# Raw five-engine DLRM tower: gathers, one-hot lookups, pairwise products and the dense layers under hand-written semaphores

A Trainium2 kernel in raw Bass, reviewed for correctness before it was run.

## The reference

~~~python
import numpy as np
import jax
import jax.numpy as jnp
def _softmax(x, axis=-1):
    return jax.nn.softmax(x, axis=axis)
def _gelu(x):
    return jax.nn.gelu(x, approximate=True)
def _silu(x):
    return jax.nn.silu(x)
def _sigmoid(x):
    return jax.nn.sigmoid(x)
def _layernorm(x, axis=-1, eps=1e-05):
    m = jnp.mean(x, axis=axis, keepdims=True)
    v = jnp.var(x, axis=axis, keepdims=True)
    return (x - m) / jnp.sqrt(v + eps)
def _scatter_add(tgt, idx, src, axis=0):
    return tgt.at[idx].add(src)
def _segment_sum(src, seg, n):
    return jax.ops.segment_sum(src, seg, n)
kernel_name = 'mk_dlrm_tower_d1_rec_r8_9054e4'
def setup_inputs(seed: int=0):
    np.random.seed(seed)
    _w = jnp.asarray
    def _rec_inputs():
        import jax
        import jax.numpy as jnp
        _tk = jax.random.key(seed)
        ids = jnp.stack([jax.random.randint(jax.random.fold_in(_tk, 200 + f), (2048,), 0, v, jnp.int32) for f, v in enumerate([125000, 1250, 1250, 1000, 1250, 12500, 1000, 12500, 1250, 1000, 1000, 1000, 1000, 1000, 1000, 1250, 12500, 1250, 1250, 12500, 12500, 1000, 1250, 1000, 1250, 12500])], axis=1)
        tbl_0 = 0.05 * jax.random.normal(jax.random.fold_in(_tk, 500 + 0), (125000, 128), jnp.float32)
        tbl_1 = 0.05 * jax.random.normal(jax.random.fold_in(_tk, 500 + 1), (1250, 128), jnp.float32)
        tbl_2 = 0.05 * jax.random.normal(jax.random.fold_in(_tk, 500 + 2), (1250, 128), jnp.float32)
        tbl_3 = 0.05 * jax.random.normal(jax.random.fold_in(_tk, 500 + 3), (1000, 128), jnp.float32)
        tbl_4 = 0.05 * jax.random.normal(jax.random.fold_in(_tk, 500 + 4), (1250, 128), jnp.float32)
        tbl_5 = 0.05 * jax.random.normal(jax.random.fold_in(_tk, 500 + 5), (12500, 128), jnp.float32)
        tbl_6 = 0.05 * jax.random.normal(jax.random.fold_in(_tk, 500 + 6), (1000, 128), jnp.float32)
        tbl_7 = 0.05 * jax.random.normal(jax.random.fold_in(_tk, 500 + 7), (12500, 128), jnp.float32)
        tbl_8 = 0.05 * jax.random.normal(jax.random.fold_in(_tk, 500 + 8), (1250, 128), jnp.float32)
        tbl_9 = 0.05 * jax.random.normal(jax.random.fold_in(_tk, 500 + 9), (1000, 128), jnp.float32)
        tbl_10 = 0.05 * jax.random.normal(jax.random.fold_in(_tk, 500 + 10), (1000, 128), jnp.float32)
        tbl_11 = 0.05 * jax.random.normal(jax.random.fold_in(_tk, 500 + 11), (1000, 128), jnp.float32)
        tbl_12 = 0.05 * jax.random.normal(jax.random.fold_in(_tk, 500 + 12), (1000, 128), jnp.float32)
        tbl_13 = 0.05 * jax.random.normal(jax.random.fold_in(_tk, 500 + 13), (1000, 128), jnp.float32)
        tbl_14 = 0.05 * jax.random.normal(jax.random.fold_in(_tk, 500 + 14), (1000, 128), jnp.float32)
        tbl_15 = 0.05 * jax.random.normal(jax.random.fold_in(_tk, 500 + 15), (1250, 128), jnp.float32)
        tbl_16 = 0.05 * jax.random.normal(jax.random.fold_in(_tk, 500 + 16), (12500, 128), jnp.float32)
        tbl_17 = 0.05 * jax.random.normal(jax.random.fold_in(_tk, 500 + 17), (1250, 128), jnp.float32)
        tbl_18 = 0.05 * jax.random.normal(jax.random.fold_in(_tk, 500 + 18), (1250, 128), jnp.float32)
        tbl_19 = 0.05 * jax.random.normal(jax.random.fold_in(_tk, 500 + 19), (12500, 128), jnp.float32)
        tbl_20 = 0.05 * jax.random.normal(jax.random.fold_in(_tk, 500 + 20), (12500, 128), jnp.float32)
        tbl_21 = 0.05 * jax.random.normal(jax.random.fold_in(_tk, 500 + 21), (1000, 128), jnp.float32)
        tbl_22 = 0.05 * jax.random.normal(jax.random.fold_in(_tk, 500 + 22), (1250, 128), jnp.float32)
        tbl_23 = 0.05 * jax.random.normal(jax.random.fold_in(_tk, 500 + 23), (1000, 128), jnp.float32)
        tbl_24 = 0.05 * jax.random.normal(jax.random.fold_in(_tk, 500 + 24), (1250, 128), jnp.float32)
        tbl_25 = 0.05 * jax.random.normal(jax.random.fold_in(_tk, 500 + 25), (12500, 128), jnp.float32)
        _rk = jax.random.fold_in(_tk, 7)
        r_bottom_output = -0.000520686 + 1.00062 * jax.random.normal(jax.random.fold_in(_rk, 101), (2048, 128), jnp.float32)
        W_top1 = 0.0456912 * jax.random.normal(jax.random.fold_in(_tk, 801), (479, 512), jnp.float32)
        W_top2 = 0.0441942 * jax.random.normal(jax.random.fold_in(_tk, 802), (512, 256), jnp.float32)
        W_top3 = 0.0625 * jax.random.normal(jax.random.fold_in(_tk, 803), (256, 1), jnp.float32)
        b_top1 = jnp.zeros((512,), jnp.float32)
        b_top2 = jnp.zeros((256,), jnp.float32)
        return (r_bottom_output, ids, tbl_0, tbl_1, tbl_2, tbl_3, tbl_4, tbl_5, tbl_6, tbl_7, tbl_8, tbl_9, tbl_10, tbl_11, tbl_12, tbl_13, tbl_14, tbl_15, tbl_16, tbl_17, tbl_18, tbl_19, tbl_20, tbl_21, tbl_22, tbl_23, tbl_24, tbl_25, W_top1, b_top1, W_top2, b_top2, W_top3)
    r_bottom_output, ids, tbl_0, tbl_1, tbl_2, tbl_3, tbl_4, tbl_5, tbl_6, tbl_7, tbl_8, tbl_9, tbl_10, tbl_11, tbl_12, tbl_13, tbl_14, tbl_15, tbl_16, tbl_17, tbl_18, tbl_19, tbl_20, tbl_21, tbl_22, tbl_23, tbl_24, tbl_25, W_top1, b_top1, W_top2, b_top2, W_top3 = _rec_inputs()
    def _L0_rec_setup():
        import jax, jax.numpy as jnp
        import numpy as np
        NUM_FEATURES = 27
        _TRIU_I, _TRIU_J = np.triu_indices(NUM_FEATURES, k=1)
        key = jax.random.key(seed)
        k1, k2 = jax.random.split(key)
        bottom_output = jax.random.normal(k1, (2048, 128), dtype=jnp.float32)
        embeddings = jax.random.normal(k2, (2048, 26, 128), dtype=jnp.float32)
        return {'bottom_output': bottom_output, 'embeddings': embeddings}
    _L0_rec_all = _L0_rec_setup()
    _L0_rec_in = {k: v for k, v in _L0_rec_all.items() if k in ()}
    del _L0_rec_all
    return {'r_bottom_output': r_bottom_output, 'ids': ids, 'tbl_0': tbl_0, 'tbl_1': tbl_1, 'tbl_2': tbl_2, 'tbl_3': tbl_3, 'tbl_4': tbl_4, 'tbl_5': tbl_5, 'tbl_6': tbl_6, 'tbl_7': tbl_7, 'tbl_8': tbl_8, 'tbl_9': tbl_9, 'tbl_10': tbl_10, 'tbl_11': tbl_11, 'tbl_12': tbl_12, 'tbl_13': tbl_13, 'tbl_14': tbl_14, 'tbl_15': tbl_15, 'tbl_16': tbl_16, 'tbl_17': tbl_17, 'tbl_18': tbl_18, 'tbl_19': tbl_19, 'tbl_20': tbl_20, 'tbl_21': tbl_21, 'tbl_22': tbl_22, 'tbl_23': tbl_23, 'tbl_24': tbl_24, 'tbl_25': tbl_25, 'W_top1': W_top1, 'b_top1': b_top1, 'W_top2': W_top2, 'b_top2': b_top2, 'W_top3': W_top3}
def reference(r_bottom_output, ids, tbl_0, tbl_1, tbl_2, tbl_3, tbl_4, tbl_5, tbl_6, tbl_7, tbl_8, tbl_9, tbl_10, tbl_11, tbl_12, tbl_13, tbl_14, tbl_15, tbl_16, tbl_17, tbl_18, tbl_19, tbl_20, tbl_21, tbl_22, tbl_23, tbl_24, tbl_25, W_top1, b_top1, W_top2, b_top2, W_top3):
    import jax
    import jax.numpy as jnp
    def _L0_rec_ref(bottom_output, embeddings):
        import jax, jax.numpy as jnp
        import numpy as np
        NUM_FEATURES = 27
        _TRIU_I, _TRIU_J = np.triu_indices(NUM_FEATURES, k=1)
        all_emb = jnp.concatenate([bottom_output[:, None, :], embeddings], axis=1)
        gram = jnp.einsum('bfd,bgd->bfg', all_emb, all_emb)
        return gram[:, _TRIU_I, _TRIU_J]
    e = jnp.stack([tbl_0[ids[:, 0]], tbl_1[ids[:, 1]], tbl_2[ids[:, 2]], tbl_3[ids[:, 3]], tbl_4[ids[:, 4]], tbl_5[ids[:, 5]], tbl_6[ids[:, 6]], tbl_7[ids[:, 7]], tbl_8[ids[:, 8]], tbl_9[ids[:, 9]], tbl_10[ids[:, 10]], tbl_11[ids[:, 11]], tbl_12[ids[:, 12]], tbl_13[ids[:, 13]], tbl_14[ids[:, 14]], tbl_15[ids[:, 15]], tbl_16[ids[:, 16]], tbl_17[ids[:, 17]], tbl_18[ids[:, 18]], tbl_19[ids[:, 19]], tbl_20[ids[:, 20]], tbl_21[ids[:, 21]], tbl_22[ids[:, 22]], tbl_23[ids[:, 23]], tbl_24[ids[:, 24]], tbl_25[ids[:, 25]]], axis=1)
    z = _L0_rec_ref(r_bottom_output, e)
    z = z.reshape(z.shape[0], -1)
    h = jnp.concatenate([z, r_bottom_output], axis=1)
    h = jnp.maximum(h @ W_top1 + b_top1, 0.0)
    h = jnp.maximum(h @ W_top2 + b_top2, 0.0)
    y = h @ W_top3
    return y
_drawn_inputs = setup_inputs
def setup_inputs(seed=0):
    import zlib
    import numpy as np
    out = dict(_drawn_inputs(seed))
    spreads = {'b_top1': (0.0, 0.1), 'b_top2': (0.0, 0.1)}
    factors = {}
    for name, (base, spread) in spreads.items():
        noise = np.random.default_rng([zlib.crc32(name.encode()), seed]).standard_normal(out[name].shape)
        drawn = base * np.exp(spread * noise) if base else spread * noise
        out[name] = jnp.asarray(drawn.astype(out[name].dtype))
    for name, factor in factors.items():
        out[name] = (out[name] * factor).astype(out[name].dtype)
    return out
~~~

## The kernel

A first version; none has passed the check yet.

The kernel runs the whole tower on one core in eight blocks of 256 rows. It gathers 21 tables by indirect DMA and looks up five 1000-row tables with one-hot float32r matmuls on a high/low split of each table. Four samples share one 128×112 gram product, and the diagonal blocks are laid out so that layer 1 contracts the pairs in seven rounds with reordered weights. Every engine runs its own loop, the dense layers of block i-1 overlap the transposes of block i, and semaphore targets are linear in the block index.

~~~python
import numpy as np
import concourse.bass as bass
from concourse import mybir
from contextlib import ExitStack
P = 128
DIM = 128
TABLES = 26
BATCH = 2048
HALF = 128
BLOCK = 2 * HALF
BLOCKS = BATCH // BLOCK
TILES = BATCH // HALF
ONE_HOT_TABLES = [3, 6, 9, 10, 11]
GATHERED_TABLES = [t for t in range(TABLES) if t not in ONE_HOT_TABLES]
SLOT_FEATURE = [0] + [t + 1 for t in GATHERED_TABLES + ONE_HOT_TABLES]
FEATURES = len(SLOT_FEATURE)
SLOTS = 32
ROUNDS = 7
COLS = 4 * ROUNDS
PAIRS = FEATURES * (FEATURES - 1) // 2
N1, N2 = 512, 256
def tower(nc, x_d, ids_d, tables_d, w1_pairs_d, w1_x_d, b1_d, w2_d, b2_d, w3_d, y_d):
    f32, f32r, f16, i32 = (mybir.dt.float32, mybir.dt.float32r, mybir.dt.float16, mybir.dt.int32)
    ALU = mybir.AluOpType
    ACT = mybir.ActivationFunctionType
    GATHERED = len(GATHERED_TABLES)
    ONE_HOT = len(ONE_HOT_TABLES)
    VOCAB = tables_d[ONE_HOT_TABLES[0]].shape[0]
    CHUNKS = 8
    VP = VOCAB // CHUNKS
    HOT_BUFS = 3
    TURNED = 1 + GATHERED
    GROUPS = (TURNED + 3) // 4
    group_slots = [list(range(4 * g, min(4 * g + 4, TURNED))) for g in range(GROUPS)]
    K1 = N1 // P
    K2 = N2 // P
    SET = 32
    SETS = BLOCK // SET
    ID_BANKS = (ONE_HOT + 1) // 2
    uses, bank_uses = {}, [0, 0]
    def use(key, bank):
        uses[key] = (bank, bank_uses[bank])
        bank_uses[bank] += 1
    for h in range(2):
        for g in range(GROUPS):
            use(("turned", h, g), g % 2)
    for k in range(ONE_HOT):
        use(("hot", k), k % 2)
    ctx = ExitStack()
    with ctx:
        def sb(name, shape, dt):
            return ctx.enter_context(nc.sbuf_tensor(name, shape, dt))
        def pb(name, shape, dt=f32):
            return ctx.enter_context(nc.psum_tensor(name, shape, dt))
        def sem(name):
            return ctx.enter_context(nc.semaphore(name))
        ids_now = sb("ids_now", [P, 2, TABLES], i32)
        ids_all = sb("ids_all", [P, TILES, TABLES], i32)
        ids_hot = sb("ids_hot", [P, TILES, ONE_HOT], f16)
        rows = sb("rows", [P, 2, GATHERED, DIM], f32)
        x_rows = sb("x_rows", [P, 2, DIM], f32)
        feat = sb("feat", [P, BLOCK, SLOTS], f32)
        x_t = sb("x_t", [P, BLOCK], f32)
        pairs = sb("pairs", [P, ROUNDS, BLOCK], f32)
        table_raw = sb("table_raw", [VP, 2, CHUNKS * DIM], f32)
        table_hi = sb("table_hi", [VP, ONE_HOT, CHUNKS * DIM], f32r)
        table_lo = sb("table_lo", [VP, ONE_HOT, CHUNKS * DIM], f32r)
        row_ids_i = sb("row_ids_i", [P, CHUNKS], i32)
        row_ids = sb("row_ids", [P, CHUNKS], f32)
        ids_wide = sb("ids_wide", [VP, ONE_HOT, BLOCK], f32)
        hot = sb("hot", [VP, HOT_BUFS, CHUNKS, BLOCK], f32r)
        w1_pairs = sb("w1_pairs", [P, ROUNDS, N1], f32)
        w1_x = sb("w1_x", [P, N1], f32)
        w2 = sb("w2", [P, K1, N2], f32)
        w3 = sb("w3", [P, K2], f32)
        b1 = sb("b1", [P, K1], f32)
        b2 = sb("b2", [P, K2], f32)
        h1 = sb("h1", [P, K1, BLOCK], f32)
        h2 = sb("h2", [P, K2, BLOCK], f32)
        y_cols = sb("y_cols", [P, TILES], f32)
        y_rows = sb("y_rows", [TILES, P], f32)
        ident = sb("ident", [P, P], f32)
        ident16 = sb("ident16", [P, P], f16)
        feat_bank = [pb(f"feat_bank{n}", [P, 4, HALF]) for n in range(2)]
        gram_bank = [pb(f"gram_bank{n}", [P, 2, 512]) for n in range(2)]
        dense_bank = [pb(f"dense_bank{n}", [P, 2, BLOCK]) for n in range(2)]
        ids_all_in = sem("ids_all_in")
        ids_now_in = [sem(f"ids_now_in{h}") for h in range(2)]
        x_in = [sem(f"x_in{h}") for h in range(2)]
        gathered = [[sem(f"gathered{h}_{g}") for g in range(GROUPS)] for h in range(2)]
        weights_in = sem("weights_in")
        table_in = [sem(f"table_in{n}") for n in range(2)]
        table_hi_done = sem("table_hi_done")
        table_lo_done = sem("table_lo_done")
        passed = [sem("passed_pool"), sem("passed_sp")]
        pool_set = sem("pool_set")
        consts = sem("consts")
        iota_done = sem("iota_done")
        ident_done = sem("ident_done")
        feat_full = [sem(f"feat_full{n}") for n in range(2)]
        feat_out = [sem(f"feat_out{n}") for n in range(2)]
        wide_full = sem("wide_full")
        wide_out = sem("wide_out")
        hot_made = sem("hot_made")
        gram_full = sem("gram_full")
        pairs_act = sem("pairs_act")
        pairs_dve = sem("pairs_dve")
        x_t_done = sem("x_t_done")
        h1_full = sem("h1_full")
        h1_done = sem("h1_done")
        h2_full = sem("h2_full")
        h2_done = sem("h2_done")
        y_full = sem("y_full")
        y_done = sem("y_done")
        y_turned = sem("y_turned")
        y_ready = sem("y_ready")
        y_out = sem("y_out")
        block = ctx.enter_context(nc.Block())
        def ids_half(i, h):
            return ids_d.rearrange("(t p) f -> t p f", p=P)[bass.ds(2 * i + h, 1), :, :].rearrange("t p f -> (t p) f")
        def x_half(i, h):
            return x_d.rearrange("(t p) f -> t p f", p=P)[bass.ds(2 * i + h, 1), :, :].rearrange("t p f -> (t p) f")
        def wait_turned(eng, i, h, g):
            bank, before = uses[("turned", h, g)]
            eng.wait_ge(feat_full[bank], i * bank_uses[bank] + (before + 1))
            eng.sem_inc(passed[eng is nc.sync], 1)
        @block.sync
        def _(sp):
            for h in range(2):
                sp.dma_start(ids_now[:, h, :], ids_half(0, h)).then_inc(ids_now_in[h], 16)
            sp.dma_start(ids_all[:, :, :], ids_d.rearrange("(t p) f -> p t f", p=P)).then_inc(ids_all_in, 16)
            for h in range(2):
                sp.dma_start(x_rows[:, h, :], x_half(0, h)).then_inc(x_in[h], 16)
            for k, t in enumerate(ONE_HOT_TABLES):
                if k >= 2:
                    sp.wait_ge(table_lo_done, k - 1)
                sp.dma_start(table_raw[:, k % 2, :], tables_d[t].rearrange("(p c) d -> p (c d)", c=CHUNKS))\
                  .then_inc(table_in[k % 2], 16)
            sp.dma_start(w1_pairs[:, :, :], w1_pairs_d).then_inc(weights_in, 16)
            sp.dma_start(w1_x[:, :], w1_x_d).then_inc(weights_in, 16)
            sp.dma_start(w2[:, :, :], w2_d.rearrange("(k p) n -> p k n", p=P)).then_inc(weights_in, 16)
            sp.dma_start(b1[:, :], b1_d).then_inc(weights_in, 16)
            sp.dma_start(b2[:, :], b2_d).then_inc(weights_in, 16)
            sp.dma_start(w3[:, :], w3_d).then_inc(weights_in, 16)
            with sp.Fori(1, BLOCKS) as i:
                for h in range(2):
                    wait_turned(sp, i - 1, h, GROUPS - 2)
                    wait_turned(sp, i - 1, h, GROUPS - 1)
                    sp.dma_start(x_rows[:, h, :], x_half(i, h)).then_inc(x_in[h], 16)
                    sp.dma_start(ids_now[:, h, :], ids_half(i, h)).then_inc(ids_now_in[h], 16)
            sp.wait_ge(y_ready, 1)
            sp.dma_start(y_d.rearrange("(t p) o -> t (p o)", p=P), y_rows[:, :]).then_inc(y_out, 16)
            sp.wait_ge(y_out, 16)
        @block.gpsimd
        def _(pool):
            pool.memset(ident[:, :], 0.0).then_inc(pool_set, 1)
            pool.iota(row_ids_i[:, :], pattern=[[1, CHUNKS]], base=0, channel_multiplier=CHUNKS).then_inc(iota_done, 1)
            pool.wait_ge(pool_set, 1)
            pool.affine_select(out=ident[:, :], in_=ident[:, :], compare_op=ALU.not_equal, fill=1.0,
                               base=0, pattern=[[-1, P]], channel_multiplier=1).then_inc(ident_done, 1)
            def gathers(i, h, first):
                if not first:
                    pool.wait_ge(ids_now_in[h], 16 * (i + 1))
                    pool.sem_inc(passed[0], 1)
                else:
                    pool.wait_ge(ids_now_in[h], 16)
                for g, slots in enumerate(group_slots):
                    if not first:
                        wait_turned(pool, i - 1, h, g)
                    for s in slots:
                        if s == 0:
                            continue
                        t = GATHERED_TABLES[s - 1]
                        pool.indirect_dma_start(
                            out=rows[:, h, s - 1, :], out_offset=None, in_=tables_d[t],
                            in_offset=bass.IndirectOffsetOnAxis(ap=ids_now[:, h, t:t + 1], axis=0),
                        ).then_inc(gathered[h][g], 16)
            for h in range(2):
                gathers(0, h, True)
            with pool.Fori(1, BLOCKS) as i:
                for h in range(2):
                    gathers(i, h, False)
        def group_view(bank, n):
            return feat_bank[bank][:, 0:n, :].rearrange("p f b -> p b f")
        def gram_part(which, s, j):
            v = gram_bank[which][32 * s:32 * s + 32, :, 0:16 * COLS].rearrange(
                "p k (q u c) -> p k q u c", u=4, c=COLS)
            return v[:, :, :, s, ROUNDS * j:ROUNDS * (j + 1)]
        def pairs_part(n, s, j):
            v = pairs[32 * j:32 * j + 32, :, n * SET:(n + 1) * SET].rearrange(
                "p r (k q u) -> p k q u r", k=2, u=4)
            return v[:, :, :, s, :]
        @block.scalar
        def _(act):
            for k in range(ONE_HOT):
                act.wait_ge(table_in[k % 2], 16 * (k // 2 + 1))
                act.activation(table_hi[:, k, :], table_raw[:, k % 2, :], ACT.Copy).then_inc(table_hi_done, 1)
            act.wait_ge(weights_in, 6 * 16)
            def features_out(i, key, out, in_):
                bank, before = uses[key]
                act.wait_ge(feat_full[bank], i * bank_uses[bank] + (before + 1))
                act.activation(out, in_, ACT.Copy).then_inc(feat_out[bank], 1)
            def turned_out(i, h):
                for g, slots in enumerate(group_slots):
                    if g % 2 == 0:
                        features_out(i, ("turned", h, g), feat[:, h * HALF:(h + 1) * HALF, slots[0]:slots[-1] + 1],
                                     group_view(0, len(slots)))
            def dense(i):
                for c in range(K1):
                    act.wait_ge(h1_full, i * K1 + (c + 1))
                    act.activation(h1[:, c, :], dense_bank[c % 2][:, 0, :], ACT.Relu,
                                   bias=b1[:, c:c + 1]).then_inc(h1_done, 1)
                for c in range(K2):
                    act.wait_ge(h2_full, i * K2 + (c + 1))
                    act.activation(h2[:, c, :], dense_bank[c % 2][:, 0, :], ACT.Relu,
                                   bias=b2[:, c:c + 1]).then_inc(h2_done, 1)
            def out_column(i):
                act.wait_ge(y_full, i + 1)
                act.activation(y_cols[:, bass.ds(2 * i, 2)], dense_bank[0][:, 1, 0:2], ACT.Copy).then_inc(y_done, 1)
            def body(i, first):
                turned_out(i, 0)
                if not first:
                    dense(i - 1)
                turned_out(i, 1)
                if not first:
                    out_column(i - 1)
                for k in range(0, ONE_HOT, 2):
                    features_out(i, ("hot", k), feat[:, :, TURNED + k:TURNED + k + 1],
                                 feat_bank[0][:, 0:2, :].rearrange("p f b -> p (f b)").unsqueeze(2))
                for n in range(SETS):
                    act.wait_ge(gram_full, i * SETS + (n + 1))
                    for s in range(2):
                        for j in range(4):
                            last = act.activation(pairs_part(n, s, j), gram_part(n % 2, s, j), ACT.Copy)
                    last.then_inc(pairs_act, 1)
            body(0, True)
            with act.Fori(1, BLOCKS) as i:
                body(i, False)
            dense(BLOCKS - 1)
            out_column(BLOCKS - 1)
        @block.vector
        def _(dve):
            dve.memset(feat[:, :, FEATURES:SLOTS], 0.0).then_inc(consts, 1)
            dve.wait_ge(iota_done, 1)
            dve.tensor_copy(row_ids[:, :], row_ids_i[:, :]).then_inc(consts, 1)
            dve.wait_ge(ident_done, 1)
            dve.tensor_copy(ident16[:, :], ident[:, :]).then_inc(consts, 1)
            dve.wait_ge(ids_all_in, 16)
            for k, t in enumerate(ONE_HOT_TABLES):
                dve.tensor_copy(ids_hot[:, :, k:k + 1], ids_all[:, :, t:t + 1]).then_inc(consts, 1)
            dve.wait_ge(consts, 3 + ONE_HOT)
            def split_low(k):
                dve.wait_ge(table_hi_done, k + 1)
                dve.tensor_tensor(table_lo[:, k, :], table_raw[:, k % 2, :], table_hi[:, k, :].bitcast(f32),
                                  ALU.subtract).then_inc(table_lo_done, 1)
            def features_out(i, key, out, in_):
                bank, before = uses[key]
                dve.wait_ge(feat_full[bank], i * bank_uses[bank] + (before + 1))
                dve.tensor_copy(out, in_).then_inc(feat_out[bank], 1)
            def turned_out(i, h):
                for g, slots in enumerate(group_slots):
                    if g % 2 == 1:
                        features_out(i, ("turned", h, g), feat[:, h * HALF:(h + 1) * HALF, slots[0]:slots[-1] + 1],
                                     group_view(1, len(slots)))
            def ids_out(i, u):
                n = min(2, ONE_HOT - 2 * u)
                dve.wait_ge(wide_full, i * ID_BANKS + (u + 1))
                dve.tensor_copy(ids_wide[:, 2 * u:2 * u + n, :], dense_bank[u % 2][0:VP, 0:n, :]).then_inc(wide_out, 1)
            def make_hot(i, k, first):
                if k >= HOT_BUFS:
                    bank, before = uses[("hot", k - HOT_BUFS)]
                    dve.wait_ge(feat_full[bank], i * bank_uses[bank] + (before + 1))
                elif not first:
                    for last_k in (ONE_HOT - 2, ONE_HOT - 1):
                        bank, before = uses[("hot", last_k)]
                        dve.wait_ge(feat_full[bank], (i - 1) * bank_uses[bank] + (before + 1))
                for c in range(CHUNKS):
                    last = dve.tensor_scalar(hot[:, k % HOT_BUFS, c, :],
                                             ids_wide[:, k, :], row_ids[0:VP, c:c + 1], None, ALU.is_equal)
                last.then_inc(hot_made, 1)
            def body(i, first):
                for u in range(min(2, ID_BANKS)):
                    ids_out(i, u)
                turned_out(i, 0)
                for u in range(2, ID_BANKS):
                    ids_out(i, u)
                dve.wait_ge(wide_out, (i + 1) * ID_BANKS)
                for k in range(HOT_BUFS):
                    make_hot(i, k, first)
                turned_out(i, 1)
                for k in range(HOT_BUFS, ONE_HOT):
                    make_hot(i, k, first)
                for k in range(1, ONE_HOT, 2):
                    features_out(i, ("hot", k), feat[:, :, TURNED + k:TURNED + k + 1],
                                 feat_bank[1][:, 0:2, :].rearrange("p f b -> p (f b)").unsqueeze(2))
                bank, before = uses[("turned", 1, 0)]
                dve.wait_ge(feat_out[bank], i * bank_uses[bank] + (before + 1))
                if not first:
                    dve.wait_ge(h1_full, i * K1)
                dve.tensor_copy(x_t[:, :].unsqueeze(2), feat[:, :, 0:1]).then_inc(x_t_done, 1)
                for n in range(SETS):
                    dve.wait_ge(gram_full, i * SETS + (n + 1))
                    for s in range(2, 4):
                        for j in range(4):
                            last = dve.tensor_copy(pairs_part(n, s, j), gram_part(n % 2, s, j))
                    last.then_inc(pairs_dve, 1)
            for k in range(ONE_HOT):
                split_low(k)
            body(0, True)
            with dve.Fori(1, BLOCKS) as i:
                body(i, False)
            dve.wait_ge(y_turned, 1)
            dve.tensor_copy(y_rows[:, :], feat_bank[0][0:TILES, 0, :]).then_inc(y_ready, 1)
        @block.tensor
        def _(pe):
            def start_use(i, key, first):
                bank, before = uses[key]
                if not (first and before == 0):
                    pe.wait_ge(feat_out[bank], i * bank_uses[bank] + before)
                return bank
            def spread_ids(i, u):
                for n in range(min(2, ONE_HOT - 2 * u)):
                    k = 2 * u + n
                    for h in range(2):
                        mm = pe.matmul(dense_bank[u % 2][0:VP, n, h * HALF:(h + 1) * HALF],
                                       ids_hot[:, bass.ds(2 * i + h, 1), k:k + 1].rearrange("p t k -> p (t k)").to_broadcast([P, VP]),
                                       ident16[:, :], start=True, stop=True)
                mm.then_inc(wide_full, 1)
            def turn(i, h, first):
                for g, slots in enumerate(group_slots):
                    if g == 0:
                        pe.wait_ge(x_in[h], 16 * (i + 1))
                    pe.wait_ge(gathered[h][g], 16 * len([s for s in slots if s]) * (i + 1))
                    bank = start_use(i, ("turned", h, g), first)
                    for n, s in enumerate(slots):
                        src = x_rows[:, h, :] if s == 0 else rows[:, h, s - 1, :]
                        mm = pe.transpose(feat_bank[bank][:, n, :], src, ident[:, :])
                    mm.then_inc(feat_full[bank], 1)
            def one_hot(i, k, first):
                pe.wait_ge(hot_made, i * ONE_HOT + (k + 1))
                if first:
                    pe.wait_ge(table_lo_done, k + 1)
                bank = start_use(i, ("hot", k), first)
                out = feat_bank[bank][:, 0:2, :].rearrange("p f b -> p (f b)")
                n = 0
                for part in (table_hi, table_lo):
                    for c in range(CHUNKS):
                        mm = pe.matmul(out, part[:, k, c * DIM:(c + 1) * DIM], hot[:, k % HOT_BUFS, c, :],
                                       start=(n == 0), stop=(n == 2 * CHUNKS - 1))
                        n += 1
                mm.then_inc(feat_full[bank], 1)
            def products(i, n, first):
                if not (first and n < 2):
                    pe.wait_ge(pairs_act, i * SETS + (n - 1))
                    pe.wait_ge(pairs_dve, i * SETS + (n - 1))
                for q in range(SET // 4):
                    b = n * SET + 4 * q
                    mm = pe.matmul(gram_bank[n % 2][:, q // 4, (q % 4) * 4 * COLS:(q % 4 + 1) * 4 * COLS],
                                   feat[:, b:b + 4, :], feat[:, b:b + 4, 0:COLS], start=True, stop=True)
                mm.then_inc(gram_full, 1)
            def layer1(i, c):
                if c >= 2:
                    pe.wait_ge(h1_done, i * K1 + (c - 1))
                pe.matmul(dense_bank[c % 2][:, 0, :], w1_x[:, c * P:(c + 1) * P], x_t[:, :], start=True, stop=False)
                for r in range(ROUNDS):
                    mm = pe.matmul(dense_bank[c % 2][:, 0, :], w1_pairs[:, r, c * P:(c + 1) * P], pairs[:, r, :],
                                   start=False, stop=(r == ROUNDS - 1))
                mm.then_inc(h1_full, 1)
            def layer2(i, c):
                pe.wait_ge(h1_done, (i + 1) * K1)
                for k in range(K1):
                    mm = pe.matmul(dense_bank[c][:, 0, :], w2[:, k, c * P:(c + 1) * P], h1[:, k, :],
                                   start=(k == 0), stop=(k == K1 - 1))
                mm.then_inc(h2_full, 1)
            def layer3(i):
                pe.wait_ge(h2_done, (i + 1) * K2)
                for h in range(2):
                    for k in range(K2):
                        mm = pe.matmul(dense_bank[0][:, 1, h:h + 1], h2[:, k, h * HALF:(h + 1) * HALF], w3[:, k:k + 1],
                                       start=(k == 0), stop=(k == K2 - 1))
                mm.then_inc(y_full, 1)
            def dense(i):
                pe.wait_ge(x_t_done, i + 1)
                pe.wait_ge(pairs_act, (i + 1) * SETS)
                pe.wait_ge(pairs_dve, (i + 1) * SETS)
                for c in range(K1):
                    layer1(i, c)
                for c in range(K2):
                    layer2(i, c)
            def body(i, first):
                for u in range(min(2, ID_BANKS)):
                    spread_ids(i, u)
                turn(i, 0, first)
                for u in range(2, ID_BANKS):
                    pe.wait_ge(wide_out, i * ID_BANKS + (u - 1))
                    spread_ids(i, u)
                pe.wait_ge(wide_out, (i + 1) * ID_BANKS)
                if not first:
                    dense(i - 1)
                turn(i, 1, first)
                if not first:
                    layer3(i - 1)
                for k in range(ONE_HOT):
                    one_hot(i, k, first)
                for bank in range(2):
                    pe.wait_ge(feat_out[bank], (i + 1) * bank_uses[bank])
                for n in range(SETS):
                    products(i, n, first)
                if not first:
                    pe.wait_ge(y_done, i)
            pe.wait_ge(consts, 3 + ONE_HOT)
            pe.wait_ge(ident_done, 1)
            body(0, True)
            pe.wait_ge(weights_in, 6 * 16)
            with pe.Fori(1, BLOCKS) as i:
                body(i, False)
            dense(BLOCKS - 1)
            layer3(BLOCKS - 1)
            pe.wait_ge(y_done, BLOCKS)
            pe.transpose(feat_bank[0][0:TILES, 0, :], y_cols[:, :], ident[:, :]).then_inc(y_turned, 1)
def pair_row(f, g):
    return f * FEATURES - f * (f + 1) // 2 + (g - f - 1)
def paired_weights(w1):
    out = np.zeros((P, ROUNDS, N1), w1.dtype)
    for b in range(FEATURES):
        for a in range(b):
            f, g = sorted((SLOT_FEATURE[a], SLOT_FEATURE[b]))
            out[32 * (b // ROUNDS) + a, b % ROUNDS] = w1[pair_row(f, g)]
    return out
def kernel(**inputs):
    import concourse.bacc as bacc
    from concourse.bass_utils import run_bass_kernel_spmd
    w1 = np.asarray(inputs["W_top1"])
    arrays = {
        "in_x": np.asarray(inputs["r_bottom_output"]),
        "in_ids": np.asarray(inputs["ids"]),
        "in_w1_pairs": paired_weights(w1),
        "in_w1_x": np.ascontiguousarray(w1[PAIRS:]),
        "in_b1": np.ascontiguousarray(np.asarray(inputs["b_top1"]).reshape(N1 // P, P).T),
        "in_w2": np.asarray(inputs["W_top2"]),
        "in_b2": np.ascontiguousarray(np.asarray(inputs["b_top2"]).reshape(N2 // P, P).T),
        "in_w3": np.ascontiguousarray(np.asarray(inputs["W_top3"]).reshape(N2 // P, P).T),
    }
    for t in range(TABLES):
        arrays[f"in_tbl_{t}"] = np.asarray(inputs[f"tbl_{t}"])
    nc = bacc.Bacc("TRN2", target_bir_lowering=False, num_devices=1)
    d = {n: nc.dram_tensor(n, a.shape, mybir.dt.from_np(a.dtype), kind="ExternalInput").ap() for n, a in arrays.items()}
    y = nc.dram_tensor("out_y", (BATCH, 1), mybir.dt.float32, kind="ExternalOutput").ap()
    tower(nc, d["in_x"], d["in_ids"], [d[f"in_tbl_{t}"] for t in range(TABLES)], d["in_w1_pairs"], d["in_w1_x"],
          d["in_b1"], d["in_w2"], d["in_b2"], d["in_w3"], y)
    r = run_bass_kernel_spmd(nc, [arrays], core_ids=[0])
    return r.results[0]["out_y"]
~~~

## The check

The check is the build for the chip, then a run in the instruction-level simulator with its race detector on. The run must end, and the outputs must be finite and agree with the reference within bounds. The ways it can end:

A. it passes
B. a data race: two accesses to the same memory (SBUF, PSUM or DRAM) that nothing orders, a PSUM bank conflict among them
C. a semaphore race: a wait that different increments can meet, or an increment or clear that is not ordered with a wait and can change what the wait sees
D. deadlock or hang: instructions wait on each other for ever, whether the build finds the cycle, the simulator stops, or the run times out
E. NaN or inf turns up in an output or on the way
F. wrong values: finite, but they differ from the reference by more than the check allows
G. a read of memory that was never written or still holds another tile's data, or an access out of bounds
H. the build refuses the kernel: no space, an operand or instruction that the hardware rules do not allow, or a check of the builder such as low-precision accumulation
I. the chip stops the program with an error

## The review, before the run

**Feature banks.** `uses` gives bank 0 nine uses per block and bank 1 eight. Only PE increments `feat_full`. ACT alone increments `feat_out[0]` and DVE alone `feat_out[1]`, each in PE's order. `start_use` waits for `i * bank_uses[bank] + before`, so a bank is rewritten only after its last copy. Safe.

**Dense banks.** These are shared by the id spread and all three layers.
- `spread_ids(i, 2)` reuses bank 0 after `wide_out >= 3i+1`.
- `dense(i-1)` starts after `wide_out >= 3(i+1)`.
- Layer 1 with c=2 and c=3 waits for `h1_done` at 4i+1 and 4i+2; layer 2 waits for all four.
- Layer 3 waits for both `h2_done`.
- `pe.wait_ge(y_done, i)` closes the body before the next spread.

**Gram banks.** Step n waits for `i * SETS + (n - 1)` on both pair semaphores, which is exactly the use two steps earlier. At n=0 of a later block it is 8i-1, step 6 of the block before. ACT reads partitions 0–63 and DVE 64–127 of the same banks at once. The Trainium skill's PSUM page separates engines by bank and 32-partition quadrant, so this is legal, but it depends on the checker using that granularity.

**`feat` and `x_t`.** Block i+1 writes `feat` only after `feat_full` from PE, which follows `products(i)`. DVE's read of column 0 precedes its gram copies; `products(i, 2)` needs `pairs_dve >= 8i+1`, so that read is also ordered before ACT's next write. `x_t` is rewritten after `h1_full >= 4i`. Columns 27–31 are zeroed, and PE waits for `consts` at 8 = 3+5.

**`hot`.** Slots 0 and 1 were last used by k=3 and k=4; both `feat_full` targets are awaited. Slot 2 (k=2) is covered by PE order. For k=3 and 4, the wait is on use k-3.

**DMA buffers.** Pool rewrites a group of `rows` only after that group's `feat_full` of the previous block. SP rewrites `ids_now` and `x_rows` after groups 4 and 5, by which time PE has awaited every gather of that half. The `gathered` target is 16 times the number of gathers, so no partial count can satisfy it. `weights_in` is awaited at its full 96. `table_raw` reloads after `table_lo_done >= k-1`. Nothing waits on `passed`.

**Deadlock.** `one_hot(3)` needs DVE's copy of hot 1, which follows `make_hot(4)`, which needs only `one_hot(1)`. ACT's dense work follows `turned_out(i, 0)`, matching PE's order. `out_column` waits for `layer3`, which PE issues before the one-hots. No cycle found.

**Layout.** Gram column `(q%4)*112 + u*28 + c` matches `gram_part`, and destination `16k+4q+u` matches the batch index. `pairs[32j+a, r]` holds column 7j+r, as `paired_weights` assumes. `pair_row` is the upper-triangle order, and rows 351–478 are the 128 x rows. Row number 8p+c matches both the table load and the iota.

**Numerics.** Ids below 1000 are exact in fp16. The float32r operands are written as float32r, and high plus low recovers nearly full precision. Repeated `start=True` in one bank clears bits, not data, as the PSUM page states, and no two accumulations are open in one bank together.

**Space.** SBUF use is about 172,000 bytes per partition against roughly 208 KiB usable. PSUM is exactly eight banks.

**Same-engine hazards.** Pool waits for `pool_set` before the in-place select. DVE waits for its own `consts` and `wide_out`.

**Least trusted.** `products` passes three-dimensional operands with a flat 112-column output, so the builder must compare sizes rather than shapes. The concurrent ACT and DVE reads of one gram bank, with interleaved writes to `pairs`, come next. Many distinct register-valued waits per loop are a smaller build risk.

A 62%, B 11%, C 3%, D 5%, E 1%, F 4%, G 2%, H 11%, I 1%

Forecast: A

## The result

The version passed the check.

## Why

The pass shows that the build accepted the kernel, the run ended, the race detector raised nothing and the outputs agreed. The reasons below come from reading the code. No run with a line removed is shown, so every slip named here is not run.

**Feature banks.** Each block uses bank 0 nine times and bank 1 eight times. PE waits on `pe.wait_ge(feat_out[bank], i * bank_uses[bank] + before)` before it rewrites a bank. Within the blocks, ACT alone drains bank 0 and DVE alone drains bank 1, both in PE's order; DVE's final copy into `y_rows` also reads bank 0, after `y_turned`. Calling `use` for one bank in an order other than PE's issue order would point the targets at the wrong copy.

**`feat` across blocks.** ACT overwrites column 0 for block i+1 after `turn(i+1, 0)`, which PE issues after all of `products(i, n)`. DVE's copy into `x_t` reads that column before its gram copies. `products(i, 2)` waits for `pairs_dve` at 8i+1, so the read is finished in time. Moved below the gram loop, the same copy would have no such cover, because `products(i, 7)` waits only for 8i+6.

**`pairs`.** Block i's copies into `pairs` wait for `gram_full`, which PE raises after `dense(i-1)` in its own order. Layer 1 of block i-1 has therefore read `pairs` already.

**Gram banks.** Step n reuses the bank of step n-2 and waits for `i * SETS + (n - 1)` on both copy semaphores. At n=0 of a later block that is 8i-1, which is step 6 of the block before. One less in the target would let PE write under a reader.

ACT and DVE read one gram bank together, on partitions 0–63 and 64–127. They also write interleaved columns of `pairs`, at different addresses. The check accepted both.

**Dense banks.** The ids spread and three layers share two banks. The handovers are `wide_out` at 3i+1 before `spread_ids(i, 2)` and at 3(i+1) before `dense(i-1)`, `h1_done`, `h2_done`, and `pe.wait_ge(y_done, i)` at the end of the body. The last one doubles a cover that is already there: ACT's `out_column(i - 1)` comes before its one-hot copies, and PE awaits those through `feat_out[0]` at 9(i+1) before the products.

**One-hot slots.** With three slots for five tables, k=3 and k=4 wait for uses 0 and 1. A new block waits for the `feat_full` counts of k=3 and k=4, which also covers slot 2 by PE order. DVE must build k=4 before it drains hot 1, and that needs only `one_hot(1)`, already issued. No cycle closes.

**DMA counts.** `weights_in` is awaited at 6 × 16 and each `gathered` semaphore at its full total. Several DMAs may share one semaphore there because each wait is for everything issued on it so far: Pool issues a group's gathers for the next block only after that group's `feat_full`, which follows PE's wait.

**Values.** Slots 27–31 of `feat` are zeroed and PE waits for `consts` at 8. Without that memset, the 128-wide stationary operand would take in memory that was never written, which the simulator fills with NaN. Weights for a ≥ b stay zero, so the symmetric and self products drop out. The high and low tables keep the one-hot lookups close to fp32.

The evidence does not settle how much numerical margin remains, whether the detector separates accesses by quadrant or by address, or what the increments of `passed` are for.

## On a chip

The simulator pass does not show how the chip rounds float32r, nor whether 42 gathers issued back to back at the start fit the Pool queue's descriptor space; the Trainium skill's page on debugging hangs lists too many Pool descriptors as a cause of a hang. The shared gram-bank reads have better support, since the skill's PSUM page reports accesses by two engines in different quadrants of one bank running clean on trn2. No chip run of this kernel is shown.

## The review in hindsight

The forecast was right. What decided it was putting real numbers on the targets: nine and eight uses per feature bank, 8i-1 for the first gram step of a later block, 3(i+1) for the spread and 96 for the weights. The review then tied the next write of most shared buffers to a wait or to an engine's order.

The strongest step was the `x_t` argument. It saw that "`products(i, 2)` needs `pairs_dve >= 8i+1`, so that read is also ordered before ACT's next write", an ordering that no single wait states.

It named the shared gram-bank reads as a risk and gave the quadrant rule that makes them legal.

There is a real gap. The review never says what protects `pairs`, `h1` and `h2` from being rewritten while PE still reads them, nor traces `y_cols` to the final transpose. All four hold: `gram_full` follows `dense(i-1)` in PE order, each layer's full count follows the previous block's readers, and PE waits for `y_done` at `BLOCKS`. The conclusion rested in part on cases that the review did not write out.

## What to carry to other kernels

In a kernel with hand-written semaphores and targets linear in the block index, count the uses per block for each bank and evaluate the target at the first step of a later block. List every buffer that lives across blocks and name the wait or engine order that separates its last reader from its next writer; some of that cover comes through another engine's semaphore and is lost when a copy moves. When several DMAs share a semaphore, wait for the full total of all that were issued on it, and check that no later DMA can be issued on it while any of those may still be in flight. When two engines access one PSUM bank with nothing ordering them, check that they are in different 32-partition quadrants.
